# First raw-Bass version of the DLRM tower: one-hot matmul lookup for small tables, indirect gathers for large ones, row-tiled pairwise Gram products and a three-layer MLP

A Trainium2 kernel in raw Bass, reviewed for correctness before it was run.

## The reference

~~~python
import numpy as np
import jax
import jax.numpy as jnp
def _softmax(x, axis=-1):
    return jax.nn.softmax(x, axis=axis)
def _gelu(x):
    return jax.nn.gelu(x, approximate=True)
def _silu(x):
    return jax.nn.silu(x)
def _sigmoid(x):
    return jax.nn.sigmoid(x)
def _layernorm(x, axis=-1, eps=1e-05):
    m = jnp.mean(x, axis=axis, keepdims=True)
    v = jnp.var(x, axis=axis, keepdims=True)
    return (x - m) / jnp.sqrt(v + eps)
def _scatter_add(tgt, idx, src, axis=0):
    return tgt.at[idx].add(src)
def _segment_sum(src, seg, n):
    return jax.ops.segment_sum(src, seg, n)
kernel_name = 'mk_dlrm_tower_d1_rec_r8_f0e18f'
def setup_inputs(seed: int=0):
    np.random.seed(seed)
    _w = jnp.asarray
    def _rec_inputs():
        import jax
        import jax.numpy as jnp
        _tk = jax.random.key(seed)
        dense_ctx = jax.random.normal(jax.random.fold_in(_tk, 190), (512, 16), jnp.float32)
        ids = jnp.stack([jax.random.randint(jax.random.fold_in(_tk, 200 + f), (512,), 0, v, jnp.int32) for f, v in enumerate([1250, 125000, 125000, 125000, 12500, 125000, 1000, 1250, 125000, 1000, 1000, 125000, 1250, 1250, 1250, 125000, 1000, 1000, 12500, 125000, 125000, 1250, 1250, 12500, 1250, 12500, 1000, 1000, 1000, 1250, 1250, 125000, 1250, 1250, 12500, 12500, 125000, 125000, 1250, 1000, 125000, 12500, 1000, 12500, 1000, 125000, 12500, 1250, 1250, 12500])], axis=1)
        tbl_0 = 0.05 * jax.random.normal(jax.random.fold_in(_tk, 500 + 0), (1250, 16), jnp.float32)
        tbl_1 = 0.05 * jax.random.normal(jax.random.fold_in(_tk, 500 + 1), (125000, 16), jnp.float32)
        tbl_2 = 0.05 * jax.random.normal(jax.random.fold_in(_tk, 500 + 2), (125000, 16), jnp.float32)
        tbl_3 = 0.05 * jax.random.normal(jax.random.fold_in(_tk, 500 + 3), (125000, 16), jnp.float32)
        tbl_4 = 0.05 * jax.random.normal(jax.random.fold_in(_tk, 500 + 4), (12500, 16), jnp.float32)
        tbl_5 = 0.05 * jax.random.normal(jax.random.fold_in(_tk, 500 + 5), (125000, 16), jnp.float32)
        tbl_6 = 0.05 * jax.random.normal(jax.random.fold_in(_tk, 500 + 6), (1000, 16), jnp.float32)
        tbl_7 = 0.05 * jax.random.normal(jax.random.fold_in(_tk, 500 + 7), (1250, 16), jnp.float32)
        tbl_8 = 0.05 * jax.random.normal(jax.random.fold_in(_tk, 500 + 8), (125000, 16), jnp.float32)
        tbl_9 = 0.05 * jax.random.normal(jax.random.fold_in(_tk, 500 + 9), (1000, 16), jnp.float32)
        tbl_10 = 0.05 * jax.random.normal(jax.random.fold_in(_tk, 500 + 10), (1000, 16), jnp.float32)
        tbl_11 = 0.05 * jax.random.normal(jax.random.fold_in(_tk, 500 + 11), (125000, 16), jnp.float32)
        tbl_12 = 0.05 * jax.random.normal(jax.random.fold_in(_tk, 500 + 12), (1250, 16), jnp.float32)
        tbl_13 = 0.05 * jax.random.normal(jax.random.fold_in(_tk, 500 + 13), (1250, 16), jnp.float32)
        tbl_14 = 0.05 * jax.random.normal(jax.random.fold_in(_tk, 500 + 14), (1250, 16), jnp.float32)
        tbl_15 = 0.05 * jax.random.normal(jax.random.fold_in(_tk, 500 + 15), (125000, 16), jnp.float32)
        tbl_16 = 0.05 * jax.random.normal(jax.random.fold_in(_tk, 500 + 16), (1000, 16), jnp.float32)
        tbl_17 = 0.05 * jax.random.normal(jax.random.fold_in(_tk, 500 + 17), (1000, 16), jnp.float32)
        tbl_18 = 0.05 * jax.random.normal(jax.random.fold_in(_tk, 500 + 18), (12500, 16), jnp.float32)
        tbl_19 = 0.05 * jax.random.normal(jax.random.fold_in(_tk, 500 + 19), (125000, 16), jnp.float32)
        tbl_20 = 0.05 * jax.random.normal(jax.random.fold_in(_tk, 500 + 20), (125000, 16), jnp.float32)
        tbl_21 = 0.05 * jax.random.normal(jax.random.fold_in(_tk, 500 + 21), (1250, 16), jnp.float32)
        tbl_22 = 0.05 * jax.random.normal(jax.random.fold_in(_tk, 500 + 22), (1250, 16), jnp.float32)
        tbl_23 = 0.05 * jax.random.normal(jax.random.fold_in(_tk, 500 + 23), (12500, 16), jnp.float32)
        tbl_24 = 0.05 * jax.random.normal(jax.random.fold_in(_tk, 500 + 24), (1250, 16), jnp.float32)
        tbl_25 = 0.05 * jax.random.normal(jax.random.fold_in(_tk, 500 + 25), (12500, 16), jnp.float32)
        tbl_26 = 0.05 * jax.random.normal(jax.random.fold_in(_tk, 500 + 26), (1000, 16), jnp.float32)
        tbl_27 = 0.05 * jax.random.normal(jax.random.fold_in(_tk, 500 + 27), (1000, 16), jnp.float32)
        tbl_28 = 0.05 * jax.random.normal(jax.random.fold_in(_tk, 500 + 28), (1000, 16), jnp.float32)
        tbl_29 = 0.05 * jax.random.normal(jax.random.fold_in(_tk, 500 + 29), (1250, 16), jnp.float32)
        tbl_30 = 0.05 * jax.random.normal(jax.random.fold_in(_tk, 500 + 30), (1250, 16), jnp.float32)
        tbl_31 = 0.05 * jax.random.normal(jax.random.fold_in(_tk, 500 + 31), (125000, 16), jnp.float32)
        tbl_32 = 0.05 * jax.random.normal(jax.random.fold_in(_tk, 500 + 32), (1250, 16), jnp.float32)
        tbl_33 = 0.05 * jax.random.normal(jax.random.fold_in(_tk, 500 + 33), (1250, 16), jnp.float32)
        tbl_34 = 0.05 * jax.random.normal(jax.random.fold_in(_tk, 500 + 34), (12500, 16), jnp.float32)
        tbl_35 = 0.05 * jax.random.normal(jax.random.fold_in(_tk, 500 + 35), (12500, 16), jnp.float32)
        tbl_36 = 0.05 * jax.random.normal(jax.random.fold_in(_tk, 500 + 36), (125000, 16), jnp.float32)
        tbl_37 = 0.05 * jax.random.normal(jax.random.fold_in(_tk, 500 + 37), (125000, 16), jnp.float32)
        tbl_38 = 0.05 * jax.random.normal(jax.random.fold_in(_tk, 500 + 38), (1250, 16), jnp.float32)
        tbl_39 = 0.05 * jax.random.normal(jax.random.fold_in(_tk, 500 + 39), (1000, 16), jnp.float32)
        tbl_40 = 0.05 * jax.random.normal(jax.random.fold_in(_tk, 500 + 40), (125000, 16), jnp.float32)
        tbl_41 = 0.05 * jax.random.normal(jax.random.fold_in(_tk, 500 + 41), (12500, 16), jnp.float32)
        tbl_42 = 0.05 * jax.random.normal(jax.random.fold_in(_tk, 500 + 42), (1000, 16), jnp.float32)
        tbl_43 = 0.05 * jax.random.normal(jax.random.fold_in(_tk, 500 + 43), (12500, 16), jnp.float32)
        tbl_44 = 0.05 * jax.random.normal(jax.random.fold_in(_tk, 500 + 44), (1000, 16), jnp.float32)
        tbl_45 = 0.05 * jax.random.normal(jax.random.fold_in(_tk, 500 + 45), (125000, 16), jnp.float32)
        tbl_46 = 0.05 * jax.random.normal(jax.random.fold_in(_tk, 500 + 46), (12500, 16), jnp.float32)
        tbl_47 = 0.05 * jax.random.normal(jax.random.fold_in(_tk, 500 + 47), (1250, 16), jnp.float32)
        tbl_48 = 0.05 * jax.random.normal(jax.random.fold_in(_tk, 500 + 48), (1250, 16), jnp.float32)
        tbl_49 = 0.05 * jax.random.normal(jax.random.fold_in(_tk, 500 + 49), (12500, 16), jnp.float32)
        _rk = jax.random.fold_in(_tk, 7)
        W_top1 = 0.0283866 * jax.random.normal(jax.random.fold_in(_tk, 801), (1241, 512), jnp.float32)
        W_top2 = 0.0441942 * jax.random.normal(jax.random.fold_in(_tk, 802), (512, 256), jnp.float32)
        W_top3 = 0.0625 * jax.random.normal(jax.random.fold_in(_tk, 803), (256, 1), jnp.float32)
        b_top1 = jnp.zeros((512,), jnp.float32)
        b_top2 = jnp.zeros((256,), jnp.float32)
        return (dense_ctx, ids, tbl_0, tbl_1, tbl_2, tbl_3, tbl_4, tbl_5, tbl_6, tbl_7, tbl_8, tbl_9, tbl_10, tbl_11, tbl_12, tbl_13, tbl_14, tbl_15, tbl_16, tbl_17, tbl_18, tbl_19, tbl_20, tbl_21, tbl_22, tbl_23, tbl_24, tbl_25, tbl_26, tbl_27, tbl_28, tbl_29, tbl_30, tbl_31, tbl_32, tbl_33, tbl_34, tbl_35, tbl_36, tbl_37, tbl_38, tbl_39, tbl_40, tbl_41, tbl_42, tbl_43, tbl_44, tbl_45, tbl_46, tbl_47, tbl_48, tbl_49, W_top1, b_top1, W_top2, b_top2, W_top3)
    dense_ctx, ids, tbl_0, tbl_1, tbl_2, tbl_3, tbl_4, tbl_5, tbl_6, tbl_7, tbl_8, tbl_9, tbl_10, tbl_11, tbl_12, tbl_13, tbl_14, tbl_15, tbl_16, tbl_17, tbl_18, tbl_19, tbl_20, tbl_21, tbl_22, tbl_23, tbl_24, tbl_25, tbl_26, tbl_27, tbl_28, tbl_29, tbl_30, tbl_31, tbl_32, tbl_33, tbl_34, tbl_35, tbl_36, tbl_37, tbl_38, tbl_39, tbl_40, tbl_41, tbl_42, tbl_43, tbl_44, tbl_45, tbl_46, tbl_47, tbl_48, tbl_49, W_top1, b_top1, W_top2, b_top2, W_top3 = _rec_inputs()
    def _L0_rec_setup():
        import jax, jax.numpy as jnp
        import numpy as np
        _NUM_FIELDS = 50
        _I_IDX, _J_IDX = np.triu_indices(_NUM_FIELDS, k=1)
        key = jax.random.key(seed)
        x = jax.random.normal(key, (2048, _NUM_FIELDS, 16), dtype=jnp.float32)
        return {'x': x}
    _L0_rec_all = _L0_rec_setup()
    _L0_rec_in = {k: v for k, v in _L0_rec_all.items() if k in ()}
    del _L0_rec_all
    return {'dense_ctx': dense_ctx, 'ids': ids, 'tbl_0': tbl_0, 'tbl_1': tbl_1, 'tbl_2': tbl_2, 'tbl_3': tbl_3, 'tbl_4': tbl_4, 'tbl_5': tbl_5, 'tbl_6': tbl_6, 'tbl_7': tbl_7, 'tbl_8': tbl_8, 'tbl_9': tbl_9, 'tbl_10': tbl_10, 'tbl_11': tbl_11, 'tbl_12': tbl_12, 'tbl_13': tbl_13, 'tbl_14': tbl_14, 'tbl_15': tbl_15, 'tbl_16': tbl_16, 'tbl_17': tbl_17, 'tbl_18': tbl_18, 'tbl_19': tbl_19, 'tbl_20': tbl_20, 'tbl_21': tbl_21, 'tbl_22': tbl_22, 'tbl_23': tbl_23, 'tbl_24': tbl_24, 'tbl_25': tbl_25, 'tbl_26': tbl_26, 'tbl_27': tbl_27, 'tbl_28': tbl_28, 'tbl_29': tbl_29, 'tbl_30': tbl_30, 'tbl_31': tbl_31, 'tbl_32': tbl_32, 'tbl_33': tbl_33, 'tbl_34': tbl_34, 'tbl_35': tbl_35, 'tbl_36': tbl_36, 'tbl_37': tbl_37, 'tbl_38': tbl_38, 'tbl_39': tbl_39, 'tbl_40': tbl_40, 'tbl_41': tbl_41, 'tbl_42': tbl_42, 'tbl_43': tbl_43, 'tbl_44': tbl_44, 'tbl_45': tbl_45, 'tbl_46': tbl_46, 'tbl_47': tbl_47, 'tbl_48': tbl_48, 'tbl_49': tbl_49, 'W_top1': W_top1, 'b_top1': b_top1, 'W_top2': W_top2, 'b_top2': b_top2, 'W_top3': W_top3}
def reference(dense_ctx, ids, tbl_0, tbl_1, tbl_2, tbl_3, tbl_4, tbl_5, tbl_6, tbl_7, tbl_8, tbl_9, tbl_10, tbl_11, tbl_12, tbl_13, tbl_14, tbl_15, tbl_16, tbl_17, tbl_18, tbl_19, tbl_20, tbl_21, tbl_22, tbl_23, tbl_24, tbl_25, tbl_26, tbl_27, tbl_28, tbl_29, tbl_30, tbl_31, tbl_32, tbl_33, tbl_34, tbl_35, tbl_36, tbl_37, tbl_38, tbl_39, tbl_40, tbl_41, tbl_42, tbl_43, tbl_44, tbl_45, tbl_46, tbl_47, tbl_48, tbl_49, W_top1, b_top1, W_top2, b_top2, W_top3):
    import jax
    import jax.numpy as jnp
    def _L0_rec_ref(x):
        import jax, jax.numpy as jnp
        import numpy as np
        _NUM_FIELDS = 50
        _I_IDX, _J_IDX = np.triu_indices(_NUM_FIELDS, k=1)
        gram = jnp.einsum('bid,bjd->bij', x, x)
        return gram[:, _I_IDX, _J_IDX]
    e = jnp.stack([tbl_0[ids[:, 0]], tbl_1[ids[:, 1]], tbl_2[ids[:, 2]], tbl_3[ids[:, 3]], tbl_4[ids[:, 4]], tbl_5[ids[:, 5]], tbl_6[ids[:, 6]], tbl_7[ids[:, 7]], tbl_8[ids[:, 8]], tbl_9[ids[:, 9]], tbl_10[ids[:, 10]], tbl_11[ids[:, 11]], tbl_12[ids[:, 12]], tbl_13[ids[:, 13]], tbl_14[ids[:, 14]], tbl_15[ids[:, 15]], tbl_16[ids[:, 16]], tbl_17[ids[:, 17]], tbl_18[ids[:, 18]], tbl_19[ids[:, 19]], tbl_20[ids[:, 20]], tbl_21[ids[:, 21]], tbl_22[ids[:, 22]], tbl_23[ids[:, 23]], tbl_24[ids[:, 24]], tbl_25[ids[:, 25]], tbl_26[ids[:, 26]], tbl_27[ids[:, 27]], tbl_28[ids[:, 28]], tbl_29[ids[:, 29]], tbl_30[ids[:, 30]], tbl_31[ids[:, 31]], tbl_32[ids[:, 32]], tbl_33[ids[:, 33]], tbl_34[ids[:, 34]], tbl_35[ids[:, 35]], tbl_36[ids[:, 36]], tbl_37[ids[:, 37]], tbl_38[ids[:, 38]], tbl_39[ids[:, 39]], tbl_40[ids[:, 40]], tbl_41[ids[:, 41]], tbl_42[ids[:, 42]], tbl_43[ids[:, 43]], tbl_44[ids[:, 44]], tbl_45[ids[:, 45]], tbl_46[ids[:, 46]], tbl_47[ids[:, 47]], tbl_48[ids[:, 48]], tbl_49[ids[:, 49]]], axis=1)
    z = _L0_rec_ref(e)
    z = z.reshape(z.shape[0], -1)
    h = jnp.concatenate([z, dense_ctx], axis=1)
    h = jnp.maximum(h @ W_top1 + b_top1, 0.0)
    h = jnp.maximum(h @ W_top2 + b_top2, 0.0)
    y = h @ W_top3
    return y
_drawn_inputs = setup_inputs
def setup_inputs(seed=0):
    import zlib
    import numpy as np
    out = dict(_drawn_inputs(seed))
    spreads = {'b_top1': (0.0, 0.1), 'b_top2': (0.0, 0.1)}
    factors = {'tbl_0': 5.47,
     'tbl_1': 4.897,
     'tbl_2': 4.37,
     'tbl_3': 4.44,
     'tbl_4': 4.58,
     'tbl_5': 4.837,
     'tbl_6': 4.315,
     'tbl_7': 4.59,
     'tbl_8': 4.895,
     'tbl_9': 4.638,
     'tbl_10': 4.604,
     'tbl_11': 4.541,
     'tbl_12': 4.307,
     'tbl_13': 4.873,
     'tbl_14': 4.717,
     'tbl_15': 4.489,
     'tbl_16': 4.89,
     'tbl_17': 4.095,
     'tbl_18': 4.721,
     'tbl_19': 5.069,
     'tbl_20': 4.494,
     'tbl_21': 4.711,
     'tbl_22': 4.774,
     'tbl_23': 5.031,
     'tbl_24': 4.527,
     'tbl_25': 4.565,
     'tbl_26': 4.634,
     'tbl_27': 5.207,
     'tbl_28': 4.58,
     'tbl_29': 4.836,
     'tbl_30': 4.932,
     'tbl_31': 5.642,
     'tbl_32': 5.038,
     'tbl_33': 4.625,
     'tbl_34': 5.383,
     'tbl_35': 4.492,
     'tbl_36': 4.617,
     'tbl_37': 4.506,
     'tbl_38': 4.659,
     'tbl_39': 4.278,
     'tbl_40': 4.789,
     'tbl_41': 5.145,
     'tbl_42': 4.726,
     'tbl_43': 4.671,
     'tbl_44': 4.854,
     'tbl_45': 4.564,
     'tbl_46': 4.642,
     'tbl_47': 4.179,
     'tbl_48': 4.746,
     'tbl_49': 4.822}
    for name, (base, spread) in spreads.items():
        noise = np.random.default_rng([zlib.crc32(name.encode()), seed]).standard_normal(out[name].shape)
        drawn = base * np.exp(spread * noise) if base else spread * noise
        out[name] = jnp.asarray(drawn.astype(out[name].dtype))
    for name, factor in factors.items():
        out[name] = (out[name] * factor).astype(out[name].dtype)
    return out
~~~

## The kernel

A first version; none has passed the check yet.

The kernel looks up 26 small tables without DMA gathers. Each id is split into a quotient and remainder by ten; a one-hot of the quotient selects ten packed rows on TensorE, and a remainder mask picks one of them. The 24 large tables use indirect DMAs. 32x32 transposes lay two samples into each 32-row group so that one matmul yields both Gram matrices, which ScalarE and VectorE copy into a K-major `z` for the first layer, with context and bias folded into the last chunk. Explicit semaphores pipeline four batch tiles, and small-table work for tile t+2 is interleaved with the first layer of tile t.

~~~python
from contextlib import ExitStack
import numpy as np
import concourse.bass as bass
from concourse import mybir
P = 128
B = 512
TILES = B // P
F = 50
D = 16
ROWS = [1250, 125000, 125000, 125000, 12500, 125000, 1000, 1250, 125000, 1000, 1000, 125000, 1250,
        1250, 1250, 125000, 1000, 1000, 12500, 125000, 125000, 1250, 1250, 12500, 1250, 12500, 1000,
        1000, 1000, 1250, 1250, 125000, 1250, 1250, 12500, 12500, 125000, 125000, 1250, 1000, 125000,
        12500, 1000, 12500, 1000, 125000, 12500, 1250, 1250, 12500]
R = 10
SMALL = [f for f in range(F) if ROWS[f] <= R * P]
LARGE = [f for f in range(F) if ROWS[f] > R * P]
SLOTS = SMALL + LARGE
NS = len(SMALL)
NL = len(LARGE)
H1 = 512
H2 = 256
Q = 4
QP = P // Q
HALF = QP // 2
SEG = 64
WIDE = F - 1 - QP
CH = WIDE
ELEN = F * 2 * D + D
JU = HALF // 2
UNITS = 2 * (Q // 2)
BC = 4
SC = 3
NBC = -(-NS // BC)
NSC = -(-NS // SC)
SMALL_UNITS = NBC + NSC
ROUND = float(2 ** 23)
def field_groups(size):
    return [(a, min(a + size, NS)) for a in range(0, NS, size)]
def build_tower(nc, ids, ids_t, ctx_t, w1, w2, b2, w3, ident_in, iota_in, out, *tables):
    f32 = mybir.dt.float32
    bf16 = mybir.dt.bfloat16
    i32 = mybir.dt.int32
    ALU = mybir.AluOpType
    ACT = mybir.ActivationFunctionType
    AX = mybir.AxisListType
    ctx = ExitStack()
    with ctx:
        def sb(name, shape, dt=f32):
            return ctx.enter_context(nc.sbuf_tensor(name, shape, dt))
        def ps(name, shape):
            return ctx.enter_context(nc.psum_tensor(name, shape, f32))
        def sem(name):
            return ctx.enter_context(nc.semaphore(name))
        ids_sb = sb("ids_sb", [P, TILES, F], i32)
        ids_t_sb = sb("ids_t_sb", [NS, B], i32)
        ident = sb("ident", [P, P])
        iota = sb("iota", [P, 1 + R])
        table = sb("table", [P, NS, R * D])
        w1_sb = sb("w1_sb", [P, CH, H1])
        w2_sb = sb("w2_sb", [P, H1 // P, H2])
        b2_sb = sb("b2_sb", [1, H2])
        w3_sb = sb("w3_sb", [P, H2])
        select = sb("select", [NS, NS, P], bf16)
        quot_f = sb("quot_f", [NS, B])
        quot_t = sb("quot_t", [NS, B], bf16)
        quot = sb("quot", [P, TILES, NS])
        rem = sb("rem", [P, TILES, NS])
        mask = sb("mask", [P, TILES, NS, R])
        onehot = sb("onehot", [P, 2, NS, P])
        picked = sb("picked", [P, SC, D, R])
        emb = sb("emb", [P, TILES, ELEN])
        cols = sb("cols", [P, HALF + QP, 2, SEG])
        mov = sb("mov", [P, HALF, F])
        z = sb("z", [P, 2, CH, P])
        ones = sb("ones", [1, P])
        h1 = sb("h1", [P, H1])
        h1t = sb("h1t", [P, H1 // P, P])
        h2w = sb("h2w", [P, H2])
        y = sb("y", [P, TILES])
        gram = ps("gram", [P, Q, 512])
        p1 = ps("p1", [P, H1])
        pt = ps("pt", [P, H1 // P, P])
        psm = ps("psm", [P, 2, 512])
        ids_loaded = sem("ids_loaded")
        ids_t_loaded = sem("ids_t_loaded")
        consts_loaded = sem("consts_loaded")
        tables_loaded = sem("tables_loaded")
        w1_loaded = sem("w1_loaded")
        w2_loaded = sem("w2_loaded")
        ctx_loaded = [sem(f"ctx_loaded{i}") for i in range(2)]
        gathered = [sem(f"gathered{t}") for t in range(TILES)]
        select_ready = sem("select_ready")
        quot_ready = sem("quot_ready")
        z_cleared = sem("z_cleared")
        small_made = sem("small_made")
        small_used = sem("small_used")
        cols_ready = sem("cols_ready")
        gram_made = sem("gram_made")
        z_low = sem("z_low")
        z_high = sem("z_high")
        z_used = sem("z_used")
        h1_ready = sem("h1_ready")
        h1t_made = sem("h1t_made")
        h1t_ready = sem("h1t_ready")
        p2_made = sem("p2_made")
        p2_used = sem("p2_used")
        y_ready = sem("y_ready")
        stored = sem("stored")
        dve_step = sem("dve_step")
        block = ctx.enter_context(nc.Block())
        emb_slots = [emb[:, t, D:].rearrange("p (s c) -> p s c", c=2 * D) for t in range(TILES)]
        def copy_unit(copy, t, u, h):
            r, qp = divmod(u, Q // 2)
            base = SEG * h
            zt = z[:, t % 2, :, :].rearrange("p c (q j) -> p q j c", q=Q)
            j0 = HALF * h + JU * r
            q = slice(2 * qp, 2 * qp + 2)
            g = gram[:, q, 0:JU * (F - 1)].rearrange("p q (j y) -> p q j y", j=JU)
            copy(zt[0:SEG, q, j0:j0 + JU, 0:WIDE], g[base:base + SEG, :, :, QP:QP + WIDE])
            copy(zt[SEG:SEG + QP, q, j0:j0 + JU, 0:QP // 2], g[base:base + QP, :, :, 0:QP:2])
            return copy(zt[SEG + QP:P, q, j0:j0 + JU, 0:QP // 2], g[base:base + QP, :, :, 1:QP:2])
        @block.sync
        def _(sp):
            sp.dma_start(ids_sb[:], ids).then_inc(ids_loaded, 16)
            sp.dma_start(ids_t_sb[:], ids_t).then_inc(ids_t_loaded, 16)
            sp.dma_start(iota[:], iota_in).then_inc(consts_loaded, 16)
            sp.dma_start(ident[:], ident_in).then_inc(consts_loaded, 16)
            for s in range(NS):
                k = ROWS[SLOTS[s]] // R
                sp.dma_start(table[0:k, s, :],
                             tables[s].rearrange("(k r) d -> k (r d)", r=R)).then_inc(tables_loaded, 16)
            sp.wait_ge(z_cleared, 1)
            for t in range(TILES):
                if t >= 2:
                    sp.wait_ge(z_used, t - 1)
                sp.dma_start(z[SEG:SEG + D, t % 2, CH - 1, :], ctx_t[:, t, :]).then_inc(ctx_loaded[t % 2], 16)
            sp.wait_ge(y_ready, TILES)
            sp.dma_start(out.rearrange("(p t) o -> p (t o)", t=TILES), y[:]).then_inc(stored, 16)
            sp.wait_ge(stored, 16)
        @block.gpsimd
        def _(pool):
            pool.wait_ge(ids_loaded, 16)
            for t in range(TILES):
                for s in range(NS, F):
                    nc.gpsimd.indirect_dma_start(
                        emb_slots[t][:, s, 0:D], None, tables[s],
                        bass.IndirectOffsetOnAxis(ap=ids_sb[:, t, s:s + 1], axis=0),
                    ).then_inc(gathered[t], 16)
        @block.scalar
        def _(act):
            act.dma_start(w1_sb[:], w1.rearrange("p (c n) -> p c n", c=CH)).then_inc(w1_loaded, 16)
            act.dma_start(w2_sb[:], w2.rearrange("(k p) n -> p k n", p=P)).then_inc(w2_loaded, 16)
            act.dma_start(b2_sb[:], b2).then_inc(w2_loaded, 16)
            act.dma_start(w3_sb[:], w3.to_broadcast([P, H2])).then_inc(w2_loaded, 16)
            act.wait_ge(consts_loaded, 32)
            nc.scalar.activation(select[:], ident[0:NS, 0:NS].unsqueeze(2).to_broadcast([NS, NS, P]),
                                 ACT.Copy).then_inc(select_ready, 1)
            for t in range(TILES):
                if t >= 2:
                    act.wait_ge(z_used, t - 1)
                for u in range(UNITS):
                    act.wait_ge(gram_made, UNITS * t + u + 1)
                    copy_unit(nc.scalar.copy, t, u, 0).then_inc(z_low, 1)
                act.wait_ge(z_used, t + 1)
                nc.scalar.activation(h1[:], p1[:], ACT.Relu).then_inc(h1_ready, 1)
                act.wait_ge(h1t_made, t + 1)
                nc.scalar.copy(h1t[:], pt[:]).then_inc(h1t_ready, 1)
        @block.vector
        def _(dve):
            steps = [0]
            def step(ins):
                steps[0] += 1
                ins.then_inc(dve_step, 1)
                dve.wait_ge(dve_step, steps[0])
            for t in range(TILES):
                strips = emb[:, t, 0:F * 2 * D].rearrange("p (s c) -> p s c", c=2 * D)
                nc.vector.memset(strips[:, :, 0:D], 0.0)
                nc.vector.memset(emb[:, t, F * 2 * D:ELEN], 0.0)
            nc.vector.memset(cols[:, :, :, F:SEG], 0.0)
            nc.vector.memset(ones[:], 1.0)
            step(nc.vector.memset(z[SEG:P, :, CH - 1, :], 0.0))
            nc.vector.memset(z[SEG + QP:SEG + QP + 1, :, CH - 1, :], 1.0).then_inc(z_cleared, 1)
            dve.wait_ge(ids_t_loaded, 16)
            step(nc.vector.tensor_scalar(quot_f[:], ids_t_sb[:], -(R - 1) / 2, 1.0 / R, ALU.add, ALU.mult))
            nc.vector.tensor_scalar(quot_t[:], quot_f[:], ROUND, -ROUND, ALU.add, ALU.add).then_inc(quot_ready, 1)
            dve.wait_ge(ids_loaded, 16)
            step(nc.vector.tensor_scalar(quot[:], ids_sb[:, :, 0:NS], -(R - 1) / 2, 1.0 / R, ALU.add, ALU.mult))
            step(nc.vector.tensor_scalar(quot[:], quot[:], ROUND, -ROUND, ALU.add, ALU.add))
            step(nc.vector.scalar_tensor_tensor(rem[:], quot[:], -float(R), ids_sb[:, :, 0:NS],
                                                ALU.mult, ALU.add))
            dve.wait_ge(consts_loaded, 32)
            for t in range(TILES):
                ins = nc.vector.tensor_tensor(mask[:, t], rem[:, t].unsqueeze(2).to_broadcast([P, NS, R]),
                                              iota[:, 1:1 + R].unsqueeze(1).to_broadcast([P, NS, R]),
                                              ALU.is_equal)
            step(ins)
            def small_tables(t):
                n = SMALL_UNITS * t
                for u, (a, b) in enumerate(field_groups(BC)):
                    dve.wait_ge(small_made, n + u + 1)
                    if t >= 2 and u == 0:
                        dve.wait_ge(small_made, SMALL_UNITS * (t - 1))
                    nc.vector.tensor_scalar(onehot[:, t % 2, a:b, :], psm[:, (n + u) % 2, 0:(b - a) * P]
                                            .rearrange("p (f b) -> p f b", b=P),
                                            iota[:, 0:1], None, ALU.is_equal).then_inc(small_used, 1)
                for u, (a, b) in enumerate(field_groups(SC)):
                    m = n + NBC + u
                    k = b - a
                    dve.wait_ge(small_made, m + 1)
                    rows = psm[:, m % 2, 0:k * R * D].rearrange("p (f r d) -> p f d r", r=R, d=D)
                    ins = nc.vector.tensor_tensor(picked[:, 0:k], rows,
                                                  mask[:, t, a:b, :].unsqueeze(2).to_broadcast([P, k, D, R]),
                                                  ALU.mult)
                    ins.then_inc(small_used, 1)
                    dve.wait_ge(small_used, m + 1)
                    step(nc.vector.tensor_reduce(emb_slots[t][:, a:b, 0:D], picked[:, 0:k], AX.X, ALU.add))
            def columns(t, a, b):
                for h in range(2):
                    src = emb[:, t, D * (1 - h) + 2 * D * a:D * (1 - h) + 2 * D * b]
                    first = HALF * (1 - h)
                    dst = cols[:, first:first + QP, h, a:b].rearrange("p j s -> p s j")
                    ins = nc.vector.transpose(dst, src.rearrange("p (s c) -> p s c", c=2 * D))
                step(ins)
                return nc.vector.tensor_tensor(mov[:, :, a:b], cols[:, HALF:QP, 0, a:b],
                                               cols[:, HALF:QP, 1, a:b], ALU.add)
            def last_layer(t):
                if t == 0:
                    dve.wait_ge(w2_loaded, 48)
                dve.wait_ge(p2_made, t + 1)
                nc.vector.scalar_tensor_tensor(h2w[:], p1[:, 0:H2], 0.0, w3_sb[:], ALU.max, ALU.mult,
                                               accum_out=y[:, t:t + 1]).then_inc(y_ready, 1)
            small_tables(0)
            small_tables(1)
            for t in range(TILES):
                if t >= 1:
                    dve.wait_ge(gram_made, UNITS * t)
                columns(t, 0, NS)
                dve.wait_ge(gathered[t], 16 * NL)
                columns(t, NS, F).then_inc(cols_ready, 1)
                if t >= 2:
                    dve.wait_ge(z_used, t - 1)
                for u in range(UNITS):
                    dve.wait_ge(gram_made, UNITS * t + u + 1)
                    copy_unit(nc.vector.tensor_copy, t, u, 1).then_inc(z_high, 1)
                if t + 2 < TILES:
                    small_tables(t + 2)
                last_layer(t)
        @block.tensor
        def _(pe):
            def small_steps(t):
                n = SMALL_UNITS * t
                for u, (a, b) in enumerate(field_groups(BC)):
                    if n + u >= 2:
                        pe.wait_ge(small_used, n + u - 1)
                    for f in range(a, b):
                        ins = nc.tensor.matmul(psm[:, (n + u) % 2, (f - a) * P:(f - a + 1) * P],
                                               select[:, f, :], quot_t[:, P * t:P * (t + 1)],
                                               start=True, stop=True)
                    ins.then_inc(small_made, 1)
                    yield
                for u, (a, b) in enumerate(field_groups(SC)):
                    m = n + NBC + u
                    pe.wait_ge(small_used, max(m - 1, n + -(-b // BC)))
                    for f in range(a, b):
                        k = ROWS[SLOTS[f]] // R
                        ins = nc.tensor.matmul(psm[:, m % 2, (f - a) * R * D:(f - a + 1) * R * D],
                                               onehot[0:k, t % 2, f, :], table[0:k, f, :],
                                               start=True, stop=True)
                    ins.then_inc(small_made, 1)
                    yield
            def gram_products(t):
                pe.wait_ge(cols_ready, t + 1)
                for u in range(UNITS):
                    r, qp = divmod(u, Q // 2)
                    if UNITS * t + u >= 2:
                        pe.wait_ge(z_low, UNITS * t + u - 1)
                        pe.wait_ge(z_high, UNITS * t + u - 1)
                    for jj in range(JU):
                        j = JU * r + jj
                        for q in (2 * qp, 2 * qp + 1):
                            rows = slice(QP * q, QP * (q + 1))
                            ins = nc.tensor.matmul(gram[:, q, jj * (F - 1):(jj + 1) * (F - 1)],
                                                   cols[rows, HALF + j, :, :].rearrange("p h s -> p (h s)"), mov[rows, j, 1:F],
                                                   start=True, stop=True)
                    ins.then_inc(gram_made, 1)
            def mlp(t, small):
                pe.wait_ge(z_low, UNITS * (t + 1))
                pe.wait_ge(z_high, UNITS * (t + 1))
                pe.wait_ge(ctx_loaded[t % 2], 16 * (t // 2 + 1))
                if t == 0:
                    pe.wait_ge(w1_loaded, 16)
                    pe.wait_ge(w2_loaded, 48)
                if t >= 1:
                    pe.wait_ge(y_ready, t)
                for c in range(CH):
                    ins = nc.tensor.matmul(p1[:], z[:, t % 2, c, :], w1_sb[:, c, :],
                                           start=(c == 0), stop=(c == CH - 1))
                    if c < CH - 1:
                        next(small, None)
                ins.then_inc(z_used, 1)
                for _ in small:
                    pass
                pe.wait_ge(h1_ready, t + 1)
                for k in range(H1 // P):
                    ins = nc.tensor.transpose(pt[:, k, :], h1[:, P * k:P * (k + 1)], ident[:])
                ins.then_inc(h1t_made, 1)
                nc.tensor.matmul(p1[:, 0:H2], ones[:], b2_sb[:], start=True, stop=False)
                pe.wait_ge(h1t_ready, t + 1)
                for k in range(H1 // P):
                    ins = nc.tensor.matmul(p1[:, 0:H2], h1t[:, k, :], w2_sb[:, k, :],
                                           start=False, stop=(k == H1 // P - 1))
                ins.then_inc(p2_made, 1)
            pe.wait_ge(select_ready, 1)
            pe.wait_ge(quot_ready, 1)
            pe.wait_ge(consts_loaded, 32)
            pe.wait_ge(z_cleared, 1)
            pe.wait_ge(tables_loaded, 16 * NS)
            for t in range(2):
                for _ in small_steps(t):
                    pass
            for t in range(TILES):
                gram_products(t)
                mlp(t, small_steps(t + 2) if t + 2 < TILES else iter(()))
def pair_index(i, j):
    return i * (2 * F - i - 1) // 2 + j - i - 1
def weight_rows():
    pairs = F * (F - 1) // 2
    bias, zero = pairs + D, pairs + D + 1
    rows = np.full((P, CH), zero)
    for yy in range(1, F):
        c, p0 = (yy - QP - 1, 0) if yy > QP else ((yy - 1) // 2, SEG + QP * ((yy - 1) % 2))
        for i in range(yy):
            a, b = sorted((SLOTS[i], SLOTS[yy]))
            rows[p0 + i, c] = pair_index(a, b)
    rows[SEG:SEG + D, CH - 1] = pairs + np.arange(D)
    rows[SEG + QP, CH - 1] = bias
    return rows
def kernel(**inputs):
    import concourse.bacc as bacc
    from concourse.bass_utils import run_bass_kernel_spmd
    a = {k: np.asarray(v) for k, v in inputs.items()}
    w1 = np.concatenate([a["W_top1"], a["b_top1"][None], np.zeros((1, H1), np.float32)])
    ids = a["ids"][:, SLOTS]
    arrays = {
        "ids": ids.reshape(P, TILES * F),
        "ids_t": ids[:, :NS].reshape(P, TILES, NS).transpose(2, 1, 0).reshape(NS, B),
        "ctx_t": a["dense_ctx"].reshape(P, TILES, D).transpose(2, 1, 0),
        "w1": w1[weight_rows()].reshape(P, CH * H1),
        "w2": a["W_top2"],
        "b2": a["b_top2"][None],
        "w3": a["W_top3"].reshape(1, H2),
        "ident": np.eye(P, dtype=np.float32),
        "iota": np.concatenate([np.arange(P)[:, None], np.tile(np.arange(R), (P, 1))], 1).astype(np.float32),
    }
    arrays = {f"in_{name}": np.ascontiguousarray(x) for name, x in arrays.items()}
    nc = bacc.Bacc("TRN2", target_bir_lowering=False, num_devices=1)
    args = []
    for name, x in arrays.items():
        args.append(nc.dram_tensor(name, x.shape, mybir.dt.from_np(x.dtype), kind="ExternalInput").ap())
    out = nc.dram_tensor("y_out", (B, 1), mybir.dt.float32, kind="ExternalOutput").ap()
    tabs = []
    for f in SLOTS:
        arrays[f"tbl_{f}"] = x = np.ascontiguousarray(a[f"tbl_{f}"])
        tabs.append(nc.dram_tensor(f"tbl_{f}", x.shape, mybir.dt.from_np(x.dtype), kind="ExternalInput").ap())
    args[0] = args[0].rearrange("p (t f) -> p t f", t=TILES)
    build_tower(nc, *args, out, *tabs)
    return run_bass_kernel_spmd(nc, [arrays], core_ids=[0]).results[0]["y_out"]
~~~

## The check

The check is the build for the chip, then a run in the instruction-level simulator with its race detector on. The run must end, and the outputs must be finite and agree with the reference within bounds. The ways it can end:

A. it passes
B. a data race: two accesses to the same memory (SBUF, PSUM or DRAM) that nothing orders, a PSUM bank conflict among them
C. a semaphore race: a wait that different increments can meet, or an increment or clear that is not ordered with a wait and can change what the wait sees
D. deadlock or hang: instructions wait on each other for ever, whether the build finds the cycle, the simulator stops, or the run times out
E. NaN or inf turns up in an output or on the way
F. wrong values: finite, but they differ from the reference by more than the check allows
G. a read of memory that was never written or still holds another tile's data, or an access out of bounds
H. the build refuses the kernel: no space, an operand or instruction that the hardware rules do not allow, or a check of the builder such as low-precision accumulation
I. the chip stops the program with an error

## The review, before the run

**Space.** The SBUF tensors total about 177 KiB per partition. PSUM uses gram 4 + p1 1 + pt 1 + psm 2 = 8 banks. Constants: NS=26, NL=24, CH=17, UNITS=4, NBC=7, NSC=9, SMALL_UNITS=16.

**psm and onehot.** Unit m uses bank m%2, and PE waits `small_used` >= m-1, so unit m-2 has been consumed. The lookup units also wait for `n + -(-b // BC)`, so their one-hots exist. VectorE makes exactly one increment per unit. `onehot[:, t % 2]` is rewritten only after the lookups of t-2. Safe.

**gram.** Unit n waits `z_low` and `z_high` >= n-1. Since n%2 selects the bank pair, unit n-2 has been read. Row group q always writes bank q, so two row tiles never share a bank. ScalarE reads partitions 0–63 and VectorE 64–127 of one bank, which are different quadrants. The Trainium skill's PSUM page measures that case as clean.

**z.** The two copiers write disjoint j ranges. The context DMA and memsets touch only chunk 16 of partitions 64–127. Reuse waits `z_used` >= t-1 on ACT, DVE and SP. `ctx_loaded` has two semaphores, and the t=2 DMA is issued only after the t=0 count was consumed. Every K row is written, because columns 50–63 of `cols` are zeroed. No NaN.

**p1, pt, h1, h1t.** The bias matmul follows `h1_ready`, the next first layer follows `y_ready` >= t, and `h1t_ready` guards pt. The b2 matmul opens the group with `start=True`. Safe.

**Same-engine reads on VectorE.** quot_f, quot, rem, mask, picked and cols each have a `step` or a semaphore wait before use.

**Deadlock.** In `mlp(t)` the 16 calls to `next(small)` match the 16 units. VectorE reaches `small_tables(t + 2)` without needing `z_used` of that tile. `last_layer(t-1)` precedes `columns(t)`, and PE meets its `p2_made` first. No cycle.

**Layout.** `cols[32q+c, 16+j, h, s]` holds sample 32q+j+16h, and `mov` holds the sum of both halves. The Gram output row is 64h+s. Chunk and partition match `weight_rows` for yy>32, odd yy and even yy. Bias is row 96 and context is rows 64–79 of chunk 16. Batch b = 4p+t holds for ids, context and output.

**Numerics: the quotient.** The code computes `(id - 4.5) * 0.1` and then adds and subtracts `ROUND = float(2 ** 23)`. For id >= 5 the value is positive, the sum lies at or above 2^23 where fp32 spacing is 1, and rounding gives id // 10. For ids 0–4 the value is negative, so the sum falls just below 2^23, where spacing is 0.5:
- id 0: 8388608 - 0.45 = 8388607.55 rounds to 8388607.5, so the quotient is -0.5.
- id 1: 8388608 - 0.35 = 8388607.65 rounds to 8388607.5, so the quotient is -0.5.
- id 2: 8388607.75 is a tie and goes to the even value 8388608, so the quotient is 0.
- ids 3 and 4 round to 0.

For ids 0 and 1 the broadcast quotient -0.5 (exact in bf16) equals no partition number in `iota[:, 0:1]`. The one-hot column is all zero, and so is the looked-up embedding. `rem` becomes 5 or 6, but it selects from zeros. The values stay finite.

Frequency: 15 small tables have 1250 rows and 11 have 1000. Over 512 samples that gives 512*(15*2/1250 + 11*2/1000), about 24 lookups. Each one erases 49 of the 1225 pair features of its sample.

Size: with embeddings of deviation about 0.235, a rough propagation gives an output error near 0.02 against an output spread near 0.15. That is about 15% on some 24 of 512 outputs, or about 3% in overall norm. fp32 rounding elsewhere is orders of magnitude smaller. An offset of 1.5*2^23 would keep spacing 1 on both sides.

**Least trust:** `ROUND` in the `quot_t` and `quot` computations. Smaller doubts are builder acceptance of the strided 3-D `transpose` output and matmul operands starting at partition 96.

A 5%, B 5%, C 1%, D 2%, E 1%, F 79%, G 2%, H 5%, I 0%

Forecast: F

## The result

The version gave wrong values.

~~~text
output 0 (512, 1): relative error 3.293e-02 (under 2e-2 is asked for); farthest at (307, 0): 0.1420748233795166 for 0.1021338701248169
~~~

## The repair

A later version passed the same check. Against the failing version:

~~~diff
--- before.py
+++ after.py
@@ -33,7 +33,7 @@
 NBC = -(-NS // BC)
 NSC = -(-NS // SC)
 SMALL_UNITS = NBC + NSC
-ROUND = float(2 ** 23)
+ROUND = 1.5 * 2 ** 23
 def field_groups(size):
     return [(a, min(a + size, NS)) for a in range(0, NS, size)]
 def build_tower(nc, ids, ids_t, ctx_t, w1, w2, b2, w3, ident_in, iota_in, out, *tables):
~~~

## Why

The fault is the constant `ROUND = float(2 ** 23)`, used in two places. One is `nc.vector.tensor_scalar(quot_t[:], quot_f[:], ROUND, -ROUND, ALU.add, ALU.add)`. The other is the matching step on `quot`. Both compute id // 10 by forming (id - 4.5) * 0.1 and then adding and subtracting a large number, so that fp32 rounding yields the nearest integer.

Write an id as 10q + r. The scaled value is q + (r - 4.5) / 10, which lies within 0.45 of q. Rounding to the nearest whole number therefore gives q with a margin of 0.05. That needs the sum to fall where fp32 spacing is exactly 1, which is from 2^23 to 2^24.

For id >= 5 the scaled value is positive, so the sum is at or above 8388608 and the method works. For ids 0 to 4 the value is negative and the sum falls below 2^23, where the spacing is 0.5:

- id 0: 8388607.55 rounds to 8388607.5, and the quotient is -0.5.
- id 1: 8388607.65 rounds to 8388607.5, and the quotient is -0.5.
- id 2: 8388607.75 is a tie, goes to the even value 8388608, and gives 0.
- ids 3 and 4 round to 8388608 and give 0.

bf16 holds -0.5 exactly, so the select matmul broadcasts it unchanged into `psm`. The `ALU.is_equal` against `iota[:, 0:1]`, which holds 0 to 127, finds no match, and the one-hot column is all zero. The lookup matmul then gives zeros. In the other path `rem` becomes 0 + 5 or 1 + 5, a valid mask position, but it selects among zeros. The embedding comes out as zero with no NaN and no error.

Each such lookup zeroes the 49 pair products of that field in that sample. Fifteen small tables have 1250 rows and eleven have 1000. About 512 * (30 / 1250 + 22 / 1000), or 24, lookups are expected to hit id 0 or 1. By this count most outputs should be untouched and a few well off. The message fits that picture: a relative error of 3.293e-02, not far over the 2e-2 limit, and a worst output of 0.142 where 0.102 was due.

The repair is one line, `ROUND = 1.5 * 2 ** 23`. The sum is now 12582912 plus a value between -0.45 and 124.45, always inside the range of spacing 1. Id 0 gives 12582911.55, which rounds to 12582912, and the quotient is 0. The line cures the arithmetic; it does not silence the check. Both uses read the same constant, so the one-hot and the remainder are corrected together. Correcting only `quot_t` would make the one-hot right and still leave `rem` at 5 or 6 for ids 0 and 1, which picks the wrong row (not run).

No other line changed, and the later version passed. Semaphores, layouts, transposes, Gram products and the MLP were therefore not the cause of this failure.

The output does not show which ids sample 307 holds, nor how many of the 512 samples are wrong. The definition of the relative error is not printed either.

## On a chip

It should do the same harm on a chip, provided its fp32 adds round to nearest: samples holding id 0 or 1 in a small table would silently get a zero embedding and a wrong score. This rests on the code's arithmetic and on the Trainium skill's VectorE page, which gives VectorE fp32 internal compute; no chip run is shown.

## The review in hindsight

The forecast and the cause were right. The deciding step was to put the lowest ids through the rounding trick one by one instead of accepting 2^23 as a familiar constant: "the sum falls just below 2^23, where spacing is 0.5". Following -0.5 into the comparison with `iota[:, 0:1]` then showed that the failure would be finite zeros, not NaN or a wrong index.

The review also counted how often ids 0 and 1 occur. From about 24 lookups it estimated "about 3% in overall norm", against a reported 3.293e-02. That step mattered, because a fault touching so few lookups could have stayed under the limit. The estimate rested on a rough propagation whose steps are not written out, and the definition of the reported error is not printed, so its closeness may be partly luck. It also named the constant, 1.5*2^23, that the repair uses.

The two smaller doubts, the strided `transpose` output and the operands starting at partition 96, were unfounded for this check: the later version kept both and passed.

## What to carry to other kernels

When a kernel rounds by adding and subtracting a large constant, work out the smallest and largest value that enters and check that every sum stays where fp32 spacing is 1. With 2^23 the exact sum for a small negative input drops into spacing 0.5, while 1.5 * 2^23 leaves room on both sides. Put the boundary ids through by hand, here 0 to 4, because a non-integer quotient fed to an equality one-hot gives a silent zero instead of an error. Then estimate how often those ids occur, since a rare fault can land just over or just under a norm-based limit.
